# A change to a kernel

A Trainium2 kernel in raw Bass. Each change is traced through the code before it is run; then its result is given, and at the end why.

## The inputs

From the reference program:

~~~python
kernel_name = 'mk_macaron_d1_jaxref_r8_3c3bdf'
~~~

The reference program's inputs, by name, type and shape:

~~~text
L0_attn_x: float32 [1, 1024, 256]
L0_attn_Wq: float32 [256, 256]
L0_attn_bq: float32 [256]
L0_attn_Wk: float32 [256, 64]
L0_attn_bk: float32 [64]
L0_attn_Wv: float32 [256, 64]
L0_attn_bv: float32 [64]
L0_attn_Wo: float32 [256, 256]
L0_attn_bo: float32 [256]
L0_ffn_gate_w: float32 [16, 256]
L0_ffn_sgate_w: float32 [1, 256]
L0_ffn_w13: float32 [16, 352, 256]
L0_ffn_w2: float32 [16, 256, 176]
L0_ffn_shared_gate_up_w: float32 [1408, 256]
L0_ffn_shared_down_w: float32 [256, 704]
~~~

## The kernel

This version passes the check below.

~~~python
import concourse.bass as bass
from concourse import mybir
from contextlib import ExitStack
F32, F16, BF16 = mybir.dt.float32, mybir.dt.float16, mybir.dt.bfloat16
ALU, ACT, AX = mybir.AluOpType, mybir.ActivationFunctionType, mybir.AxisListType
P = 128
T, D = 1024, 256
TT = T // P
KC = D // P
NE, FE, FS = 16, 176, 704
TOPK = 4
FEXP = NE * FE
MX = FEXP // P
MT = -(-(FEXP + FS) // P)
WC = 3 * D
NG = NE + 1
NC = 2
CH = T // NC
TPC = TT // NC
NH, NKV, HD = 32, 8, 8
GQ = NH // NKV
QW, KW = NH * HD, NKV * HD
QKV = QW + 2 * KW
ROW = 32
GLO = P // ROW
GHI = NKV // GLO
EPS = 1e-5
WS = 64.0
NEG = -1.0e30
SCALE = HD ** -0.5
RING = 3
LEAD = (0.0, 0.0, 0.0, 0.0)
ORDER = (3, 7, 6, 5, 4, 2, 1, 0)
RINGED = ("pj", "kx", "q1", "m", "q2", "f1", "f2b", "f3")
def coefficient_spans():
    spans = []
    for m in range(MT):
        f0 = m * P
        if m < MX:
            e = f0 // FE
            cut = min(P, (e + 1) * FE - f0)
            nxt = e + 1
        else:
            e, cut, nxt = NE, P, NE
        if cut == P:
            cut, nxt = P // 2, e
        spans.append([(m, 0, cut, e), (m, cut, P - cut, nxt)])
    return spans
def attention_schedule():
    PE, DVE, ACTE, POOL = range(4)
    streams = [[], [], [], []]
    for t in range(TT):
        streams[1] += [("pj", t), ("sp", t), ("kx", t)]
    k = 0
    for i, t in enumerate(ORDER):
        streams[0].append(("q1", i))
        for h in range(NH):
            for kc in range(t // 4 + 1):
                streams[0].append(("m", k, i, h, kc))
                k += 1
        streams[0] += [("mx", i), ("q2", i)]
    n, last = 0, None
    for i, t in enumerate(ORDER):
        for g in range(GHI):
            for kt in range(t + 1):
                streams[3] += [("st", n, pair, 2 * i + g, g, kt, i) for pair in range(2)]
                if last:
                    streams[3].append(("pv",) + last)
                    if last[3] == ORDER[last[4]]:
                        streams[3].append(("o", last[1]))
                last = (n, 2 * i + g, g, kt, i)
                n += 1
        streams[2] += [("f1", 2 * i), ("f1", 2 * i + 1), ("f2a", i), ("f2b", i), ("f3", i)]
    streams[3] += [("pv",) + last, ("o", last[1])]
    def work(e):
        kind, t = e[0], e[1]
        if kind == "pj":
            return [(PE, 1.0), (DVE, 0.8), (POOL, 3.0)], [("sp", t - 2)]
        if kind == "sp":
            return [(ACTE, 0.9), (DVE, 0.7)], [("pj", t)]
        if kind == "kx":
            return [(PE, 0.15), (ACTE, 1.1)], [("sp", t)]
        if kind == "q1":
            return [(PE, 0.5), (ACTE, 1.0)], [("kx", ORDER[t])]
        if kind == "m":
            cols = min(4, ORDER[e[2]] + 1 - 4 * e[4]) * P
            return [(PE, 0.06 + cols / 2400), (DVE, 0.07 + cols / 960)], [("q1", e[2])]
        if kind == "mx":
            return [(DVE, 0.6)], []
        if kind == "q2":
            return [(PE, 0.5), (ACTE, 1.0)], [("mx", t), ("last_st", t - 2)]
        if kind == "st":
            diag = e[5] == ORDER[e[6]]
            return [(PE, 0.9 if diag else 0.45), (ACTE, 0.95)], [("q2", e[6]), ("st", e[1] - 1, e[2])]
        if kind == "pv":
            return [(PE, 1.4)], [("st", t, 1), ("o", e[2] - 1)] + [("pj", e[4])]
        if kind == "o":
            return [(ACTE, 0.55)], [("last_pv", t), ("f1", t - 2)]
        if kind == "f1":
            return [(PE, 0.5), (DVE, 0.9)], [("o", t), ("f2a", t // 2 - 1)]
        if kind == "f2a":
            return [(ACTE, 0.3), (DVE, 0.4)], [("f1", 2 * t + 1)]
        if kind == "f2b":
            return [(PE, 0.25), (ACTE, 0.55)], [("f2a", t)]
        return [(PE, 0.7), (DVE, 0.4)], [("f2b", t)]
    free, done, ring, events, at = [0.0] * 4, {}, [0.0] * RING, [], [0] * 4
    def start(e):
        ops, after = work(e)
        begin = free[ops[0][0]]
        for a in after:
            if min(x for x in a[1:2]) < 0:
                continue
            if a not in done:
                return None
            begin = max(begin, done[a])
        if e[0] in RINGED:
            begin = max(begin, ring[0])
        return begin
    while any(at[i] < len(streams[i]) for i in range(4)):
        ready = [(b, i) for i in range(4) if at[i] < len(streams[i])
                 for b in [start(streams[i][at[i]])] if b is not None]
        _, i, begin = min((b - LEAD[i], i, b) for b, i in ready)
        e = streams[i][at[i]]
        at[i] += 1
        now = begin
        for engine, cost in work(e)[0]:
            now = max(now, free[engine]) + cost
            free[engine] = now
            now += 0.15
        done[e if e[0] != "st" else e[:3]] = now
        if e[0] == "pv" and e[4] == ORDER[e[5]]:
            done[("last_pv", e[2])] = now
        if e[0] == "st" and e[2:3] + e[4:6] == (1, GHI - 1, ORDER[e[6]]):
            done[("last_st", e[6])] = now
        if e[0] in RINGED:
            ring = ring[1:] + [now]
        events.append(e)
    return events
def build(nc, x_in, w_in, gate_in, qkvo_in, bias_in, rope_in, ident_in, mask_in, out, stages=3):
    ctx = ExitStack()
    with ctx:
        def sb(name, shape, dt):
            return ctx.enter_context(nc.sbuf_tensor(name, shape, dt))
        def sem(name):
            return ctx.enter_context(nc.semaphore(name))
        psum = ctx.enter_context(nc.psum_tensor("psum", [P, 8 * 512], F32))
        bank = [psum[:, 512 * i:512 * (i + 1)] for i in range(8)]
        coef_dram = [nc.dram_tensor(f"coef_dram{f}", (NG, T), F32).ap() for f in range(2)]
        x_res = sb("x_res", [P, TT, D], F32)
        xT = sb("xT", [P, 2, KC, T], F16)
        W_hi = sb("W_hi", [P, MT, WC], F16)
        W_lo = sb("W_lo", [P, MT, WC], F16)
        gate_f = sb("gate_f", [P, KC, NG], F32)
        gate_h = sb("gate_h", [P, 2, KC, NG], F16)
        qkvo_h = sb("qkvo_h", [P, 2, KC, QKV + D], F16)
        bias = sb("bias", [P, QKV + D], F32)
        rope = sb("rope", [P, 2, TT, HD], F32)
        ident = sb("ident", [P, P], F32)
        ident16 = sb("ident16", [P, P], F16)
        identb = sb("identb", [P, P], BF16)
        maskf = sb("maskf", [P, 2, P], F32)
        maskb = sb("maskb", [P, 2, P], BF16)
        w_stage = sb("w_stage", [P, 2, WC], F32)
        R1 = sb("R1", [P, 4096], F32)
        R2 = sb("R2", [P, 4096], F32)
        xn = R1[:, 0:2048].rearrange("p (t d) -> p t d", t=TT)
        x_hl = R1[:, 2048:4096].bitcast(F16).rearrange("p (a t d) -> p a t d", a=2, t=TT)
        v = R1[:, 0:2048].rearrange("p (s c n) -> p s c n", s=2, c=NC)
        hc = R1[:, 2048:3072].rearrange("p (c n) -> p c n", c=NC)
        sg = R1[:, 3072:4096].rearrange("p (c n) -> p c n", c=NC)
        hT = R2[:, 0:2048].bitcast(F16).rearrange("p (a s n) -> p a s n", a=2, s=2)
        C = R2[:, 2048:4096].rearrange("p (s n) -> p s n", s=2)
        qaug = R2[:, :].bitcast(F16).rearrange("p (t h r) -> p t h r", t=TT, r=ROW)
        prob = R1[:, :].rearrange("p (s g n) -> p s g n", s=2, g=GLO)
        kT = sb("kT", [P, NKV, T], F16)
        qkvo_f = kT[:, :, :].rearrange("p g n -> p (g n)").bitcast(F32)[:, 0:KC * (QKV + D)]\
            .rearrange("p (k n) -> p k n", k=KC)
        kaug = sb("kaug", [P, TT, NKV, ROW], F16)
        vals = sb("vals", [P, TT, NKV, 32], F32)
        qkv = sb("qkv", [P, 2, QKV], F32)
        rot_a = sb("rot_a", [P, 2, QW + KW], F32)
        rot_b = sb("rot_b", [P, QW + KW], F32)
        qT1 = sb("qT1", [P, 2, GHI * GQ, P], F16)
        qT2 = sb("qT2", [P, 2, GHI * GQ, P], F16)
        m_part = sb("m_part", [P, NH, 2], F32)
        m_row = sb("m_row", [P, NH], F32)
        oT = sb("oT", [P, 2, 512], F32)
        o_rs = sb("o_rs", [P, 2, GQ, GLO], F32)
        o_tok = sb("o_tok", [P, D], F32)
        o_hl = sb("o_hl", [P, 2, D], F16)
        oTT = sb("oTT", [P, 2, KC, P], F16)
        st = sb("st", [P, TT, 6], F32)
        mv = sb("mv", [P, TT, 2], F32)
        sd = sb("sd", [P, TT], F32)
        rs = sb("rs", [P, TT], F32)
        lg = sb("lg", [P, TT, NG], F32)
        mx = sb("mx", [P, TT], F32)
        ex = sb("ex", [P, TT, NG], F32)
        den = sb("den", [P, TT, 2], F32)
        rden = sb("rden", [P, TT, 2], F32)
        pr = sb("pr", [P, TT, NE + TOPK], F32)
        top = sb("top", [P, TT, 8], F32)
        rest = sb("rest", [P, TT, NE + TOPK], F32)
        cf = sb("cf", [P, TT, NG], F32)
        cT = sb("cT", [NG, T], F32)
        s_x = [sem(f"s_x{t}") for t in range(TT)]
        s_const = sem("s_const")
        s_qkvo = sem("s_qkvo")
        s_w = [sem(f"s_w{i}") for i in range(2)]
        s_dve = sem("s_dve")
        s_pool = sem("s_pool")
        s_whi = sem("s_whi")
        s_wlo = sem("s_wlo")
        s_ghi = sem("s_ghi")
        s_glo = sem("s_glo")
        s_var = sem("s_var")
        s_sd = sem("s_sd")
        s_xn = sem("s_xn")
        s_xh = sem("s_xh")
        s_xl = sem("s_xl")
        s_xps = sem("s_xps")
        s_xT = sem("s_xT")
        s_lg = sem("s_lg")
        s_d = sem("s_d")
        s_ex = sem("s_ex")
        s_cf = sem("s_cf")
        s_cps = sem("s_cps")
        s_cT = sem("s_cT")
        s_cdram = sem("s_cdram")
        s_C = [sem(f"s_C{i}") for i in range(2)]
        s_gu = [sem(f"s_gu{c}") for c in range(NC)]
        s_sg = [sem(f"s_sg{c}") for c in range(NC)]
        s_v = [sem(f"s_v{c}") for c in range(NC)]
        s_hc = [sem(f"s_hc{c}") for c in range(NC)]
        s_hhi = [sem(f"s_hhi{c}") for c in range(NC)]
        s_hlo = [sem(f"s_hlo{c}") for c in range(NC)]
        s_y = [sem(f"s_y{c}") for c in range(NC)]
        s_res = sem("s_res")
        s_ident = sem("s_ident")
        s_out = sem("s_out")
        s_qkvo_h = sem("s_qkvo_h")
        s_qkvo_l = sem("s_qkvo_l")
        s_ready = sem("s_ready")
        s_xb = sem("s_xb")
        s_vals = sem("s_vals")
        s_rot = sem("s_rot")
        s_qkhi = sem("s_qkhi")
        s_qklo = sem("s_qklo")
        s_fill = [sem(f"s_fill{i}") for i in range(RING)]
        s_free = [sem(f"s_free{i}") for i in range(RING)]
        s_m = sem("s_m")
        s_st = sem("s_st")
        s_exp = sem("s_exp")
        s_pv = sem("s_pv")
        s_oT = sem("s_oT")
        s_ohi = sem("s_ohi")
        s_olo = sem("s_olo")
        N_CONST = 5 * 16
        events = attention_schedule()
        turn = {e: n for n, e in enumerate(e for e in events if e[0] in RINGED)}
        last_m = {e[2]: e for e in events if e[0] == "m"}
        ring_bank = [bank[4], bank[5], bank[7]]
        unit_end = {e[2]: e[1] + 1 for e in events if e[0] == "pv"}
        def filled(eng, e):
            eng.wait_ge(s_fill[turn[e] % RING], turn[e] // RING + 1)
            return ring_bank[turn[e] % RING]
        def taken(eng, e):
            eng.wait_ge(s_free[turn[e] % RING], turn[e] // RING + 1)
        def free_of(e):
            return s_free[turn[e] % RING]
        block = ctx.enter_context(nc.Block())
        @block.sync
        def _(sp):
            xv = x_in.rearrange("(t p) d -> t p d", p=P)
            for t in range(TT):
                sp.dma_start(x_res[:, t, :], xv[t]).then_inc(s_x[t], 16)
            sp.dma_start(gate_f[:], gate_in).then_inc(s_const, 16)
            sp.dma_start(ident[:], ident_in).then_inc(s_const, 16)
            sp.dma_start(maskf[:], mask_in).then_inc(s_const, 16)
            sp.dma_start(bias[:], bias_in).then_inc(s_const, 16)
            sp.dma_start(rope[:], rope_in).then_inc(s_const, 16)
            sp.dma_start(qkvo_f, qkvo_in).then_inc(s_qkvo, 16)
            def coefficients(f):
                sp.wait_ge(s_cT, 2 * (f + 1))
                sp.dma_start(coef_dram[f], cT[:]).then_inc(s_cdram, 16)
                sp.wait_ge(s_cdram, 16 * (f + 1))
                for m, pair in enumerate(coefficient_spans()):
                    M = f * MT + m
                    if M >= 2:
                        sp.wait_ge(s_hc[0], M - 1)
                        sp.wait_ge(s_hc[1], M - 1)
                    for _, p0, n, e in pair:
                        sp.dma_start(C[p0:p0 + n, m % 2, :],
                                     coef_dram[f][e:e + 1, :].to_broadcast([n, T])).then_inc(s_C[m % 2], 16)
            coefficients(0)
            if stages == 3:
                coefficients(1)
            ov = out.rearrange("(t p) d -> p t d", p=P)
            for b in range(4):
                sp.wait_ge(s_res, {1: b + 1, 2: 4, 3: 4 + b + 1}[stages])
                if stages == 2:
                    taken(sp, ('f3', ORDER.index(2 * b)))
                    taken(sp, ('f3', ORDER.index(2 * b + 1)))
                sp.dma_start(ov[:, 2 * b:2 * b + 2, :], x_res[:, 2 * b:2 * b + 2, :]).then_inc(s_out, 16)
            sp.wait_ge(s_out, 64)
        @block.gpsimd
        def _(pool):
            def weighted(f, m, j, c):
                M = f * MT + m
                pool.wait_ge(s_v[c], M + 1)
                pool.wait_ge(s_C[j], 32 * (M // 2 + 1) if isinstance(M, int) else 16 * (M - j) + 32)
                if not isinstance(M, int) or M >= 1:
                    pool.wait_ge(s_hlo[c], M)
                nc.gpsimd.tensor_tensor(hc[:, c, :], v[:, j, c, :], C[:, j, c * CH:(c + 1) * CH],
                                        ALU.mult).then_inc(s_hc[c], 1)
            def constants():
                pool.wait_ge(s_qkvo_l, 1)
                nc.gpsimd.memset(kT[:, :, :].rearrange("p g n -> p (g n)").bitcast(F32), 0.0)
                nc.gpsimd.memset(kaug[:], 0.0)
                nc.gpsimd.memset(vals[:], 0.0).then_inc(s_pool, 1)
                pool.wait_ge(s_pool, 1)
                nc.gpsimd.memset(kaug[:, :, :, 24:26], 1.0)
                nc.gpsimd.memset(vals[:, :, :, HD:HD + 1], 1.0).then_inc(s_ready, 1)
            def ffn(f, between=None):
                def step(s, j):
                    for c in range(NC):
                        weighted(f, s - 1, 1 - j, c)
                step(1, 1)
                step(2, 0)
                if between:
                    between()
                step(3, 1)
                with pool.Fori(2, MT // 2 - 1) as i:
                    step(2 * i, 0)
                    step(2 * i + 1, 1)
                step(MT - 2, 0)
                step(MT - 1, 1)
                for c in range(NC):
                    weighted(f, MT - 1, 1, c)
            ffn(0, constants)
            if stages == 1:
                return
            for c in range(NC):
                pool.wait_ge(s_y[c], MT)
            nc.gpsimd.memset(qaug[:, :, :, 24:32], 0.0).then_inc(s_ready, 1)
            for t in range(TT):
                taken(pool, ("pj", t))
                if t >= 2:
                    pool.wait_ge(s_qklo, t - 1)
                x = qkv[:, t % 2, 0:QW + KW].rearrange("p (h n e) -> p h n e", n=HD // 2, e=2)
                cos = rope[:, 0, t, :].unsqueeze(1).to_broadcast([P, NH + NKV, HD])
                sin = rope[:, 1, t, :].rearrange("p (n e) -> p n e", e=2).unsqueeze(1)\
                    .to_broadcast([P, NH + NKV, HD // 2, 2])
                ra = rot_a[:, t % 2, :]
                nc.gpsimd.tensor_tensor(ra.rearrange("p (h d) -> p h d", d=HD),
                                        qkv[:, t % 2, 0:QW + KW].rearrange("p (h d) -> p h d", d=HD),
                                        cos, ALU.mult)
                nc.gpsimd.tensor_tensor(rot_b[:].rearrange("p (h n e) -> p h n e", n=HD // 2, e=2),
                                        x[:, :, :, ::-1], sin, ALU.mult).then_inc(s_pool, 1)
                pool.wait_ge(s_pool, 2 + t)
                nc.gpsimd.tensor_tensor(ra, ra, rot_b[:], ALU.add).then_inc(s_rot, 1)
                pool.wait_ge(s_rot, t + 1)
                if t == 0:
                    pool.wait_ge(s_xn, 2 * TT)
                nc.gpsimd.tensor_tensor(x_res[:, t, :], x_res[:, t, :], bias[:, QKV:QKV + D],
                                        ALU.add).then_inc(s_xb, 1)
                pool.wait_ge(s_xb, t + 1)
            if stages == 3:
                ffn(1)
        @block.scalar
        def _(act):
            def load_weights(m, j):
                if not isinstance(m, int) or m >= 2:
                    act.wait_ge(s_wlo, m - 1)
                src = w_in[m] if isinstance(m, int) else w_in[bass.ds(m, 1), :, :].rearrange("o p n -> p (o n)")
                act.dma_start(w_stage[:, j, :], src).then_inc(s_w[j], 16)
            def weights_high(m, j):
                act.wait_ge(s_w[j], 16 * (m // 2 + 1) if isinstance(m, int) else 8 * (m - j) + 16)
                nc.scalar.activation(W_hi[:, m, :], w_stage[:, j, :], ACT.Copy, scale=WS).then_inc(s_whi, 1)
            def layer_norm(r):
                act.wait_ge(s_var, r + 1)
                nc.scalar.activation(sd[:], mv[:, :, 1], ACT.Sqrt).then_inc(s_sd, 1)
                def evacuate(t):
                    act.wait_ge(s_xps, r * TT + t + 1)
                    ps = bank[t % 4][:, 0:256].bitcast(F16).rearrange("p (a k n) -> p a k n", a=2, k=KC)
                    nc.scalar.activation(xT[:, :, :, t * P:(t + 1) * P], ps, ACT.Copy).then_inc(s_xT, 1)
                for t in range(TT):
                    act.wait_ge(s_xn, r * TT + t + 1)
                    nc.scalar.activation(x_hl[:, 0, t, :], xn[:, t, :], ACT.Copy).then_inc(s_xh, 1)
                    if t >= 1:
                        evacuate(t - 1)
                evacuate(TT - 1)
            def silu(f, m, c):
                M = f * MT + m
                act.wait_ge(s_gu[c], M + 1)
                if not isinstance(M, int) or M >= 1:
                    act.wait_ge(s_v[c], M)
                nc.scalar.activation(sg[:, c, :], bank[c][:, :], ACT.Silu, scale=1.0 / WS).then_inc(s_sg[c], 1)
            def high(f, m, j, c):
                M = f * MT + m
                act.wait_ge(s_hc[c], M + 1)
                if not isinstance(M, int) or M >= 2:
                    act.wait_ge(s_y[c], M - 1)
                nc.scalar.activation(hT[:, 0, j, c * CH:(c + 1) * CH], hc[:, c, :], ACT.Copy).then_inc(s_hhi[c], 1)
            def ffn(f):
                act.wait_ge(s_d, f + 1)
                nc.scalar.activation(ex[:], lg[:], ACT.Exp).then_inc(s_ex, 1)
                def step(s, j):
                    if f == 0 and (not isinstance(s, int) or s + 2 < MT):
                        load_weights(s + 2, j)
                    if f == 0 and (not isinstance(s, int) or s + 1 < MT):
                        weights_high(s + 1, 1 - j)
                    for c in range(NC):
                        silu(f, s, c)
                        if not isinstance(s, int) or s >= 2:
                            high(f, s - 1, 1 - j, c)
                step(0, 0)
                step(1, 1)
                for h in range(2):
                    act.wait_ge(s_cps, 2 * f + h + 1)
                    nc.scalar.activation(cT[:, h * 512:(h + 1) * 512], bank[7 - h][0:NG, :],
                                         ACT.Copy).then_inc(s_cT, 1)
                for c in range(NC):
                    high(f, 0, 0, c)
                step(2, 0)
                step(3, 1)
                with act.Fori(2, MT // 2 - 1) as i:
                    step(2 * i, 0)
                    step(2 * i + 1, 1)
                step(MT - 2, 0)
                step(MT - 1, 1)
                for c in range(NC):
                    high(f, MT - 1, 1, c)
            load_weights(0, 0)
            load_weights(1, 1)
            act.wait_ge(s_const, N_CONST)
            nc.scalar.activation(gate_h[:, 0], gate_f[:], ACT.Copy, scale=WS).then_inc(s_ghi, 1)
            weights_high(0, 0)
            layer_norm(0)
            act.wait_ge(s_qkvo, 16)
            nc.scalar.activation(qkvo_h[:, 0], qkvo_f, ACT.Copy, scale=WS).then_inc(s_qkvo_h, 1)
            ffn(0)
            if stages == 1:
                return
            layer_norm(1)
            for e in events:
                kind, t = e[0], e[1]
                if kind == "sp":
                    act.wait_ge(s_rot, t + 1)
                    if t == 0:
                        act.wait_ge(s_ready, 2)
                    q = rot_a[:, t % 2, 0:QW].rearrange("p (h d) -> p h d", d=HD).unsqueeze(2)
                    k = rot_a[:, t % 2, QW:QW + KW].rearrange("p (h d) -> p h d", d=HD).unsqueeze(2)
                    nc.scalar.activation(qaug[:, t].rearrange("p h (a d) -> p h a d", d=HD)[:, :, 0:4:2, :],
                                         q.to_broadcast([P, NH, 2, HD]), ACT.Copy)
                    nc.scalar.activation(kaug[:, t].rearrange("p h (a d) -> p h a d", d=HD)[:, :, 0:2, :],
                                         k.to_broadcast([P, NKV, 2, HD]), ACT.Copy).then_inc(s_qkhi, 1)
                elif kind == "kx":
                    ps = filled(act, e)[:, 0:P].bitcast(F16).rearrange("p (a n) -> p a n", a=GHI)
                    for g in range(GLO):
                        rows = slice(ROW * g, ROW * (g + 1))
                        ins = nc.scalar.activation(kT[rows, g:NKV:GLO, t * P:(t + 1) * P], ps[rows], ACT.Copy)
                    ins.then_inc(free_of(e), 1)
                elif kind in ("q1", "q2"):
                    ps = filled(act, e)
                    dst = qT1 if kind == "q1" else qT2
                    nc.scalar.activation(dst[:, t % 2].rearrange("p a n -> p (a n)"), ps.bitcast(F16),
                                         ACT.Copy).then_inc(free_of(e), 1)
                elif kind == "st":
                    n, pair = e[1], e[2]
                    act.wait_ge(s_st, 2 * n + pair + 1)
                    if n >= 2:
                        act.wait_ge(s_pv, n - 1)
                    nc.scalar.activation(prob[:, n % 2, 2 * pair:2 * pair + 2, :].rearrange("p g n -> p (g n)"),
                                         psum[:, 1024 * pair:1024 * (pair + 1)], ACT.Exp,
                                         scale=SCALE).then_inc(s_exp, 1)
                elif kind == "o":
                    u = t
                    act.wait_ge(s_pv, unit_end[u])
                    if u >= 2:
                        taken(act, ("f1", u - 2))
                    nc.scalar.activation(oT[:, u % 2, :], bank[6], ACT.Copy).then_inc(s_oT, 1)
                elif kind == "f2a":
                    taken(act, ("f1", 2 * t))
                    taken(act, ("f1", 2 * t + 1))
                    nc.scalar.activation(o_hl[:, 0], o_tok[:], ACT.Copy).then_inc(s_ohi, 1)
                elif kind == "f2b":
                    ps = filled(act, e)
                    nc.scalar.activation(oTT[:, :, :, :].rearrange("p a k n -> p (a k n)"),
                                         ps[:, 0:256].bitcast(F16), ACT.Copy).then_inc(free_of(e), 1)
            if stages == 3:
                layer_norm(2)
                ffn(1)
        @block.vector
        def _(dve):
            chain = [0]
            def link(ins):
                chain[0] += 1
                ins.then_inc(s_dve, 1)
                dve.wait_ge(s_dve, chain[0])
            def layer_norm(r):
                for t in range(TT):
                    if r == 0:
                        dve.wait_ge(s_x[t], 16)
                    elif r == 1:
                        dve.wait_ge(s_res, t // 2 + 1)
                    else:
                        taken(dve, ("f3", ORDER.index(t)))
                    ins = nc.vector.bn_stats(st[:, t, :], x_res[:, t, :])
                link(ins)
                for t in range(TT):
                    ins = nc.vector.bn_aggr(mv[:, t, :], st[:, t, :])
                link(ins)
                nc.vector.tensor_scalar(mv[:, :, 1], mv[:, :, 1], EPS, None, ALU.add).then_inc(s_var, 1)
                dve.wait_ge(s_sd, r + 1)
                link(nc.vector.reciprocal(rs[:], sd[:]))
                def low(t):
                    dve.wait_ge(s_xh, r * TT + t + 1)
                    nc.vector.tensor_tensor(x_hl[:, 1, t, :], xn[:, t, :], x_hl[:, 0, t, :],
                                            ALU.subtract).then_inc(s_xl, 1)
                for t in range(TT):
                    nc.vector.tensor_scalar(xn[:, t, :], x_res[:, t, :], mv[:, t, 0:1], rs[:, t:t + 1],
                                            ALU.subtract, ALU.mult).then_inc(s_xn, 1)
                    if t >= 1:
                        low(t - 1)
                low(TT - 1)
            def router(f):
                dve.wait_ge(s_lg, f + 1)
                link(nc.vector.tensor_scalar(lg[:], bank[6][:, 0:TT * NG].rearrange("p (t e) -> p t e", t=TT),
                                             1.0 / WS, None, ALU.mult))
                link(nc.vector.tensor_reduce(mx[:], lg[:, :, 0:NE], axis=AX.X, op=ALU.max))
                nc.vector.tensor_tensor(lg[:, :, 0:NE], lg[:, :, 0:NE],
                                        mx[:, :].unsqueeze(2).to_broadcast([P, TT, NE]), ALU.subtract)
                nc.vector.tensor_scalar(lg[:, :, NE:NG], lg[:, :, NE:NG], -1.0, None, ALU.mult).then_inc(s_d, 1)
                dve.wait_ge(s_ex, f + 1)
                nc.vector.tensor_reduce(den[:, :, 0:1], ex[:, :, 0:NE], axis=AX.X, op=ALU.add)
                link(nc.vector.tensor_scalar(den[:, :, 1:2], ex[:, :, NE:NG], 1.0, None, ALU.add))
                link(nc.vector.reciprocal(rden[:], den[:]))
                nc.vector.tensor_tensor(pr[:, :, 0:NE], ex[:, :, 0:NE],
                                        rden[:, :, 0:1].to_broadcast([P, TT, NE]), ALU.mult)
                link(nc.vector.tensor_copy(cf[:, :, NE:NG], rden[:, :, 1:2]))
                for t in range(TT):
                    ins = nc.vector.max(top[:, t, :], pr[:, t, :])
                link(ins)
                link(nc.vector.memset(top[:, :, TOPK:8], -1.0))
                for t in range(TT):
                    ins = nc.vector.match_replace(out=rest[:, t, :], in_to_replace=top[:, t, :],
                                                  in_values=pr[:, t, :], imm_value=0.0)
                link(ins)
                nc.vector.tensor_tensor(cf[:, :, 0:NE], pr[:, :, 0:NE], rest[:, :, 0:NE],
                                        ALU.subtract).then_inc(s_cf, 1)
            def weights_low(m, j):
                dve.wait_ge(s_whi, m + 1)
                nc.vector.scalar_tensor_tensor(out=W_lo[:, m, :], in0=w_stage[:, j, :], scalar=WS,
                                               in1=W_hi[:, m, :], op0=ALU.mult,
                                               op1=ALU.subtract).then_inc(s_wlo, 1)
            def gated(f, m, j, c):
                M = f * MT + m
                dve.wait_ge(s_sg[c], M + 1)
                if not isinstance(M, int) or M >= 2:
                    dve.wait_ge(s_hc[c], M - 1)
                nc.vector.scalar_tensor_tensor(out=v[:, j, c, :], in0=bank[2 + c][:, :], scalar=1.0 / WS,
                                               in1=sg[:, c, :], op0=ALU.mult, op1=ALU.mult).then_inc(s_v[c], 1)
            def low(f, m, j, c):
                M = f * MT + m
                dve.wait_ge(s_hhi[c], M + 1)
                nc.vector.tensor_tensor(hT[:, 1, j, c * CH:(c + 1) * CH], hc[:, c, :],
                                        hT[:, 0, j, c * CH:(c + 1) * CH], ALU.subtract).then_inc(s_hlo[c], 1)
            def ffn(f):
                router(f)
                def step(s, j):
                    if f == 0 and (not isinstance(s, int) or s + 1 < MT):
                        weights_low(s + 1, 1 - j)
                    for c in range(NC):
                        gated(f, s, j, c)
                        if not isinstance(s, int) or s >= 2:
                            low(f, s - 1, 1 - j, c)
                step(0, 0)
                step(1, 1)
                if f == 0:
                    dve.wait_ge(s_qkvo_h, 1)
                    nc.vector.scalar_tensor_tensor(out=qkvo_h[:, 1], in0=qkvo_f, scalar=WS, in1=qkvo_h[:, 0],
                                                   op0=ALU.mult, op1=ALU.subtract).then_inc(s_qkvo_l, 1)
                for c in range(NC):
                    low(f, 0, 0, c)
                step(2, 0)
                step(3, 1)
                with dve.Fori(2, MT // 2 - 1) as i:
                    step(2 * i, 0)
                    step(2 * i + 1, 1)
                step(MT - 2, 0)
                step(MT - 1, 1)
                for c in range(NC):
                    low(f, MT - 1, 1, c)
                for b in range(4):
                    dve.wait_ge(s_y[b // 2], (f + 1) * MT)
                    xr = x_res[:, 2 * b:2 * b + 2, :]
                    nc.vector.scalar_tensor_tensor(out=xr, in0=bank[4 + b][:, :].rearrange("p (t d) -> p t d", t=2),
                                                   scalar=0.5 / WS, in1=xr, op0=ALU.mult,
                                                   op1=ALU.add).then_inc(s_res, 1)
            dve.wait_ge(s_const, N_CONST)
            nc.vector.tensor_copy(ident16[:], ident[:])
            nc.vector.tensor_copy(identb[:], ident[:])
            nc.vector.memset(pr[:, :, NE:NE + TOPK], -1.0)
            nc.vector.tensor_copy(maskb[:], maskf[:]).then_inc(s_ident, 1)
            layer_norm(0)
            dve.wait_ge(s_ghi, 1)
            nc.vector.scalar_tensor_tensor(out=gate_h[:, 1], in0=gate_f[:], scalar=WS, in1=gate_h[:, 0],
                                           op0=ALU.mult, op1=ALU.subtract).then_inc(s_glo, 1)
            weights_low(0, 0)
            ffn(0)
            if stages == 1:
                return
            layer_norm(1)
            for e in events:
                kind, t = e[0], e[1]
                if kind == "pj":
                    ps = filled(dve, e)
                    if t >= 2:
                        dve.wait_ge(s_rot, t - 1)
                    nc.vector.scalar_tensor_tensor(out=qkv[:, t % 2, :], in0=ps[:, 0:QKV], scalar=1.0 / WS,
                                                   in1=bias[:, 0:QKV], op0=ALU.mult,
                                                   op1=ALU.add).then_inc(free_of(e), 1)
                    taken(dve, e)
                    if t == 0:
                        dve.wait_ge(s_ready, 1)
                    nc.vector.tensor_copy(vals[:, t, :, 0:HD],
                                          qkv[:, t % 2, QW + KW:QKV].rearrange("p (h d) -> p h d", d=HD)
                                          ).then_inc(s_vals, 1)
                elif kind == "sp":
                    dve.wait_ge(s_qkhi, t + 1)
                    q = rot_a[:, t % 2, 0:QW].rearrange("p (h d) -> p h d", d=HD)
                    k = rot_a[:, t % 2, QW:QW + KW].rearrange("p (h d) -> p h d", d=HD)
                    nc.vector.tensor_tensor(qaug[:, t, :, HD:2 * HD], q, qaug[:, t, :, 0:HD], ALU.subtract)
                    nc.vector.tensor_tensor(kaug[:, t, :, 2 * HD:3 * HD], k, kaug[:, t, :, 0:HD],
                                            ALU.subtract).then_inc(s_qklo, 1)
                elif kind == "m":
                    _, k, i, h, kc = e
                    t = ORDER[i]
                    ps = filled(dve, e)
                    n = min(4, t + 1 - 4 * kc) * P
                    nc.vector.tensor_reduce(m_part[:, h, kc:kc + 1], ps[:, 0:n], axis=AX.X,
                                            op=ALU.max).then_inc(free_of(e), 1)
                elif kind == "mx":
                    i, t = t, ORDER[t]
                    taken(dve, last_m[i])
                    if t >= 4:
                        link(nc.vector.tensor_tensor(m_row[:], m_part[:, :, 0], m_part[:, :, 1], ALU.max))
                    else:
                        link(nc.vector.tensor_copy(m_row[:], m_part[:, :, 0]))
                    link(nc.vector.tensor_scalar(qaug[:, t, :, 24], m_row[:], -1.0, None, ALU.mult))
                    nc.vector.scalar_tensor_tensor(out=qaug[:, t, :, 25], in0=m_row[:], scalar=-1.0,
                                                   in1=qaug[:, t, :, 24], op0=ALU.mult,
                                                   op1=ALU.subtract).then_inc(s_m, 1)
                    dve.wait_ge(s_m, i + 1)
                elif kind == "f1":
                    u = t
                    ps = filled(dve, e).rearrange("p (j g r) -> p j g r", j=GQ, g=GLO)
                    if u >= 2:
                        taken(dve, ("f1", u - 2))
                    link(nc.vector.reciprocal(o_rs[:, u % 2], ps[:, :, :, HD]))
                    if u % 2 == 0 and u >= 2:
                        dve.wait_ge(s_olo, u // 2)
                    o = o_tok[:, (u % 2) * P:(u % 2 + 1) * P].rearrange("p (g j d) -> p j g d", g=GLO, j=GQ)
                    nc.vector.tensor_tensor(o, ps[:, :, :, 0:HD],
                                            o_rs[:, u % 2].unsqueeze(3).to_broadcast([P, GQ, GLO, HD]),
                                            ALU.mult).then_inc(free_of(e), 1)
                elif kind == "f2a":
                    dve.wait_ge(s_ohi, t + 1)
                    nc.vector.tensor_tensor(o_hl[:, 1], o_tok[:], o_hl[:, 0], ALU.subtract).then_inc(s_olo, 1)
                elif kind == "f3":
                    ps = filled(dve, e)
                    t = ORDER[t]
                    dve.wait_ge(s_xb, t + 1)
                    nc.vector.scalar_tensor_tensor(out=x_res[:, t, :], in0=ps[:, 0:D], scalar=1.0 / WS,
                                                   in1=x_res[:, t, :], op0=ALU.mult,
                                                   op1=ALU.add).then_inc(free_of(e), 1)
            if stages == 3:
                layer_norm(2)
                ffn(1)
        @block.tensor
        def _(pe):
            def split_product(o, stat, mov, k_parts, first=True, last=True, **kw):
                n = 0
                for k in range(k_parts):
                    for a, b in ((0, 0), (0, 1), (1, 0)):
                        ins = nc.tensor.matmul(o, stat(a, k), mov(b, k), start=first and n == 0,
                                               stop=last and n == 3 * k_parts - 1, **kw)
                        n += 1
                return ins
            def layer_norm(r):
                for t in range(TT):
                    pe.wait_ge(s_xl, r * TT + t + 1)
                    if t >= 4:
                        pe.wait_ge(s_xT, r * TT + t - 3)
                    ps = bank[t % 4][:, 0:256].bitcast(F16)
                    for a in range(2):
                        for k in range(KC):
                            q = a * KC + k
                            ins = nc.tensor.transpose(ps[:, q * P:(q + 1) * P],
                                                      x_hl[:, a, t, k * P:(k + 1) * P], ident16[:])
                    ins.then_inc(s_xps, 1)
            def gate_up(f, m, c):
                M = f * MT + m
                if f == 0:
                    pe.wait_ge(s_wlo, m + 1)
                if not isinstance(M, int) or M >= 1:
                    pe.wait_ge(s_v[c], M)
                parts = (W_hi, W_lo)
                for u in range(2):
                    ins = split_product(
                        bank[2 * u + c][:, :],
                        lambda a, k: parts[a][:, m, (2 * u + k) * P:(2 * u + k + 1) * P],
                        lambda b, k: xT[:, b, k, c * CH:(c + 1) * CH], KC)
                ins.then_inc(s_gu[c], 1)
            def down(f, m, j, c, first=False, last=False):
                M = f * MT + m
                pe.wait_ge(s_hlo[c], M + 1)
                parts = (W_hi, W_lo)
                for t in range(c * TPC, (c + 1) * TPC):
                    o = bank[4 + t // 2][:, (t % 2) * D:(t % 2 + 1) * D]
                    ins = split_product(o, lambda a, k: hT[:, a, j, t * P:(t + 1) * P],
                                        lambda b, k: parts[b][:, m, 2 * D:3 * D], 1,
                                        first=first and t % 2 == 0, last=last, skip_group_check=True)
                ins.then_inc(s_y[c], 1)
            def ffn(f):
                for t in range(TT):
                    pe.wait_ge(s_xT, f * 2 * TT + t + 1)
                    if f == 0 and t == 0:
                        pe.wait_ge(s_glo, 1)
                    ins = split_product(bank[6][:, t * NG:(t + 1) * NG],
                                        lambda a, k: xT[:, a, k, t * P:(t + 1) * P],
                                        lambda b, k: gate_h[:, b, k, :], KC)
                ins.then_inc(s_lg, 1)
                def step(s, j, **kw):
                    for c in range(NC):
                        gate_up(f, s, c)
                        if not isinstance(s, int) or s >= 2:
                            down(f, s - 2, j, c, **kw)
                step(0, 0)
                step(1, 1)
                pe.wait_ge(s_cf, f + 1)
                for t in range(TT):
                    ins = nc.tensor.transpose(bank[7 - t // 4][0:NG, (t % 4) * P:(t % 4 + 1) * P],
                                              cf[:, t, :], ident[:])
                    if t % 4 == 3:
                        ins.then_inc(s_cps, 1)
                for c in range(NC):
                    gate_up(f, 2, c)
                    if c == 0:
                        pe.wait_ge(s_cT, 2 * (f + 1))
                    down(f, 0, 0, c, first=True)
                step(3, 1)
                with pe.Fori(2, MT // 2 - 1) as i:
                    step(2 * i, 0)
                    step(2 * i + 1, 1)
                step(MT - 2, 0)
                step(MT - 1, 1)
                for c in range(NC):
                    down(f, MT - 2, 0, c)
                for c in range(NC):
                    down(f, MT - 1, 1, c, last=True)
            pe.wait_ge(s_ident, 1)
            layer_norm(0)
            ffn(0)
            if stages == 1:
                return
            layer_norm(1)
            for e in events:
                kind, t = e[0], e[1]
                if kind in RINGED:
                    k = turn[e]
                    out_bank, full = ring_bank[k % RING], s_fill[k % RING]
                    if k >= RING:
                        pe.wait_ge(s_free[k % RING], k // RING)
                if kind == "pj":
                    pe.wait_ge(s_xT, TT + t + 1)
                    split_product(out_bank[:, 0:QKV], lambda a, k: xT[:, a, k, t * P:(t + 1) * P],
                                  lambda b, k: qkvo_h[:, b, k, 0:QKV], KC).then_inc(full, 1)
                elif kind == "kx":
                    pe.wait_ge(s_qklo, t + 1)
                    ps = out_bank[:, 0:P].bitcast(F16)
                    for a in range(GHI):
                        ins = nc.tensor.transpose(ps[:, a * P:(a + 1) * P],
                                                  kaug[:, t, GLO * a:GLO * (a + 1), :].rearrange("p h r -> p (h r)"),
                                                  ident16[:])
                    ins.then_inc(full, 1)
                elif kind in ("q1", "q2"):
                    i, t = t, ORDER[t]
                    if kind == "q2":
                        pe.wait_ge(s_m, i + 1)
                    else:
                        taken(pe, ("kx", t))
                    ps = out_bank.bitcast(F16)
                    for q in range(GHI * GQ):
                        ins = nc.tensor.transpose(ps[:, q * P:(q + 1) * P],
                                                  qaug[:, t, GLO * q:GLO * (q + 1), :].rearrange("p h r -> p (h r)"),
                                                  ident16[:])
                    ins.then_inc(full, 1)
                elif kind == "m":
                    _, k, i, h, kc = e
                    t = ORDER[i]
                    if (h, kc) == (0, 0):
                        taken(pe, ("q1", i))
                    g = h // (GQ * GLO) * GLO + h % GLO
                    n = min(4, t + 1 - 4 * kc) * P
                    diag = kc == t // 4
                    if diag:
                        nc.tensor.matmul(out_bank[:, n - P:n], identb[:], maskb[:, 0, :],
                                         start=True, stop=False, skip_group_check=True)
                    nc.tensor.matmul(out_bank[:, 0:n], qT1[:, i % 2, h // GLO, :],
                                     kT[:, g, kc * 512:kc * 512 + n], start=not diag, stop=True,
                                     skip_group_check=diag).then_inc(full, 1)
                elif kind == "st":
                    _, n, pair, u, gh, kt, i = e
                    t = ORDER[i]
                    if n >= 1:
                        pe.wait_ge(s_exp, 2 * (n - 1) + pair + 1)
                    if kt == 0 and pair == 0:
                        taken(pe, ("q2", i))
                    for gl in (2 * pair, 2 * pair + 1):
                        ins = nc.tensor.matmul(bank[gl], kT[:, gh * GLO + gl, kt * P:(kt + 1) * P],
                                               qT2[:, i % 2, gh * GQ:(gh + 1) * GQ, :], start=True, stop=kt != t)
                        if kt == t:
                            ins = nc.tensor.matmul(bank[gl].rearrange("p (j n) -> p j n", j=GQ), identb[:],
                                                   maskb[:, 1, :].unsqueeze(1).to_broadcast([P, GQ, P]),
                                                   start=False, stop=True)
                    ins.then_inc(s_st, 1)
                elif kind == "pv":
                    _, n, u, gh, kt, i = e
                    t = ORDER[i]
                    pe.wait_ge(s_exp, 2 * n + 2)
                    if kt == 0:
                        pe.wait_ge(s_vals, t + 1)
                    if kt == 0 and u >= 1:
                        pe.wait_ge(s_oT, u)
                    for gl in range(GLO):
                        ins = nc.tensor.matmul(bank[6][32 * gl:32 * (gl + 1), :], vals[:, kt, gh * GLO + gl, :],
                                               prob[:, n % 2, gl, :], start=kt == 0, stop=kt == t)
                    ins.then_inc(s_pv, 1)
                elif kind == "f1":
                    u = t
                    pe.wait_ge(s_oT, u + 1)
                    for j in range(GQ):
                        ins = nc.tensor.transpose(out_bank[:, j * P:(j + 1) * P], oT[:, u % 2, j * P:(j + 1) * P],
                                                  ident[:])
                    ins.then_inc(full, 1)
                elif kind == "f2b":
                    pe.wait_ge(s_olo, t + 1)
                    ps = out_bank[:, 0:256].bitcast(F16)
                    for a in range(2):
                        for k in range(KC):
                            q = a * KC + k
                            ins = nc.tensor.transpose(ps[:, q * P:(q + 1) * P], o_hl[:, a, k * P:(k + 1) * P],
                                                      ident16[:])
                    ins.then_inc(full, 1)
                elif kind == "f3":
                    taken(pe, ("f2b", t))
                    split_product(out_bank[:, 0:D], lambda a, k: oTT[:, a, k, :],
                                  lambda b, k: qkvo_h[:, b, k, QKV:QKV + D], KC).then_inc(full, 1)
            if stages == 3:
                layer_norm(2)
                ffn(1)
def kernel(L0_attn_x, L0_attn_Wq, L0_attn_bq, L0_attn_Wk, L0_attn_bk, L0_attn_Wv, L0_attn_bv, L0_attn_Wo,
           L0_attn_bo, L0_ffn_gate_w, L0_ffn_sgate_w, L0_ffn_w13, L0_ffn_w2, L0_ffn_shared_gate_up_w,
           L0_ffn_shared_down_w, stages=3):
    import numpy as np
    import concourse.bacc as bacc
    from concourse.bass_utils import run_bass_kernel_spmd
    nc, arrays, shape = program_and_arrays(np, bacc, L0_attn_x, L0_attn_Wq, L0_attn_bq, L0_attn_Wk, L0_attn_bk,
                                           L0_attn_Wv, L0_attn_bv, L0_attn_Wo, L0_attn_bo, L0_ffn_gate_w,
                                           L0_ffn_sgate_w, L0_ffn_w13, L0_ffn_w2, L0_ffn_shared_gate_up_w,
                                           L0_ffn_shared_down_w, stages)
    r = run_bass_kernel_spmd(nc, [arrays], core_ids=[0])
    return r.results[0]["out_dram"].reshape(shape)
def program_and_arrays(np, bacc, x, Wq, bq, Wk, bk, Wv, bv, Wo, bo, gate_w, sgate_w, w13, w2, sgu, sdn, stages=3):
    f32 = np.float32
    x, Wq, bq, Wk, bk, Wv, bv, Wo, bo, gate_w, sgate_w, w13, w2, sgu, sdn = (
        np.asarray(a) for a in (x, Wq, bq, Wk, bk, Wv, bv, Wo, bo, gate_w, sgate_w, w13, w2, sgu, sdn))
    def lhs(rows):
        full = np.zeros((MT * P, D), f32)
        full[:len(rows)] = rows
        return full.reshape(MT, P, KC, P).transpose(0, 3, 2, 1).reshape(MT, P, D)
    gate_rows = np.concatenate([w13[:, :FE].reshape(FEXP, D), sgu[:FS]])
    up_rows = np.concatenate([w13[:, FE:].reshape(FEXP, D), sgu[FS:]])
    down = np.zeros((MT * P, D), f32)
    down[:FEXP + FS] = np.concatenate([w2.transpose(0, 2, 1).reshape(FEXP, D), sdn.T])
    w = np.concatenate([lhs(gate_rows), lhs(up_rows), down.reshape(MT, P, D)], axis=2)
    gates = np.concatenate([gate_w, sgate_w]).T.reshape(KC, P, NG).transpose(1, 0, 2)
    order = np.arange(QW).reshape(GHI, GLO, GQ, HD).transpose(0, 2, 1, 3).reshape(-1)
    qkvo = np.concatenate([Wq[:, order], Wk, Wv, Wo], axis=1).reshape(KC, P, QKV + D).transpose(1, 0, 2)
    biases = np.broadcast_to(np.concatenate([bq[order], bk, bv, bo]), (P, QKV + D))
    inv = (f32(1.0) / np.power(f32(10000.0), np.arange(0, HD, 2, dtype=f32) / f32(HD))).astype(f32)
    ang = np.repeat(np.outer(np.arange(T, dtype=f32), inv).astype(f32), 2, axis=1)
    sign = np.tile(np.array([-1.0, 1.0], f32), HD // 2)
    rope = np.stack([np.cos(ang), np.sin(ang) * sign]).astype(f32).reshape(2, TT, P, HD).transpose(2, 0, 1, 3)
    ident = np.eye(P, dtype=f32)
    after = np.triu(np.full((P, P), NEG, f32), 1)
    mask = np.stack([after, after.T], axis=1)
    arrays = {"x_dram": x.reshape(T, D), "w_dram": w, "gate_dram": gates, "qkvo_dram": qkvo, "bias_dram": biases,
              "rope_dram": rope, "ident_dram": ident, "mask_dram": mask}
    arrays = {k: np.ascontiguousarray(a) for k, a in arrays.items()}
    nc = bacc.Bacc("TRN2", target_bir_lowering=False, num_devices=1)
    aps = [nc.dram_tensor(k, a.shape, F32, kind="ExternalInput").ap() for k, a in arrays.items()]
    out = nc.dram_tensor("out_dram", (T, D), F32, kind="ExternalOutput").ap()
    build(nc, *aps, out, stages=stages)
    return nc, arrays, x.shape
~~~

## The check

Each version is built for the chip and then run in the instruction-level simulator with its race detector on. The run must end, and the outputs must be finite and agree with the reference within bounds. A version can fail by a data race, a semaphore race, a deadlock, NaN or inf, wrong values, a read of memory that it has not written, or a refusal by the build. The simulator fills memory that was never written with NaN and refuses most reads of bytes that still belong to an earlier tile.

## Change 1, to the kernel above

~~~diff
--- before.py
+++ after.py
@@ -49,8 +49,8 @@
 def attention_schedule():
     PE, DVE, ACTE, POOL = range(4)
     streams = [[], [], [], []]
-    for t in range(TT):
-        streams[1] += [("pj", t), ("sp", t), ("kx", t)]
+    for t in range(-2, TT):
+        streams[1] += [("sp", t)] * (t >= 0) + [("pj", t + 2)] * (t + 2 < TT) + [("kx", t)] * (t >= 0)
     k = 0
     for i, t in enumerate(ORDER):
         streams[0].append(("q1", i))
@@ -75,7 +75,7 @@
     def work(e):
         kind, t = e[0], e[1]
         if kind == "pj":
-            return [(PE, 1.0), (DVE, 0.8), (POOL, 3.0)], [("sp", t - 2)]
+            return [(PE, 1.0), (DVE, 1.2), (POOL, 1.8)], [("sp", t - 2)]
         if kind == "sp":
             return [(ACTE, 0.9), (DVE, 0.7)], [("pj", t)]
         if kind == "kx":
@@ -179,7 +179,7 @@
         vals = sb("vals", [P, TT, NKV, 32], F32)
         qkv = sb("qkv", [P, 2, QKV], F32)
         rot_a = sb("rot_a", [P, 2, QW + KW], F32)
-        rot_b = sb("rot_b", [P, QW + KW], F32)
+        rot_b = sb("rot_b", [P, 2, QW + KW], F32)
         qT1 = sb("qT1", [P, 2, GHI * GQ, P], F16)
         qT2 = sb("qT2", [P, 2, GHI * GQ, P], F16)
         m_part = sb("m_part", [P, NH, 2], F32)
@@ -243,6 +243,7 @@
         s_ready = sem("s_ready")
         s_xb = sem("s_xb")
         s_vals = sem("s_vals")
+        s_swap = sem("s_swap")
         s_rot = sem("s_rot")
         s_qkhi = sem("s_qkhi")
         s_qklo = sem("s_qklo")
@@ -347,24 +348,18 @@
                 taken(pool, ("pj", t))
                 if t >= 2:
                     pool.wait_ge(s_qklo, t - 1)
-                x = qkv[:, t % 2, 0:QW + KW].rearrange("p (h n e) -> p h n e", n=HD // 2, e=2)
                 cos = rope[:, 0, t, :].unsqueeze(1).to_broadcast([P, NH + NKV, HD])
-                sin = rope[:, 1, t, :].rearrange("p (n e) -> p n e", e=2).unsqueeze(1)\
-                    .to_broadcast([P, NH + NKV, HD // 2, 2])
                 ra = rot_a[:, t % 2, :]
                 nc.gpsimd.tensor_tensor(ra.rearrange("p (h d) -> p h d", d=HD),
                                         qkv[:, t % 2, 0:QW + KW].rearrange("p (h d) -> p h d", d=HD),
-                                        cos, ALU.mult)
-                nc.gpsimd.tensor_tensor(rot_b[:].rearrange("p (h n e) -> p h n e", n=HD // 2, e=2),
-                                        x[:, :, :, ::-1], sin, ALU.mult).then_inc(s_pool, 1)
+                                        cos, ALU.mult).then_inc(s_pool, 1)
                 pool.wait_ge(s_pool, 2 + t)
-                nc.gpsimd.tensor_tensor(ra, ra, rot_b[:], ALU.add).then_inc(s_rot, 1)
-                pool.wait_ge(s_rot, t + 1)
-                if t == 0:
-                    pool.wait_ge(s_xn, 2 * TT)
+                pool.wait_ge(s_swap, t + 1)
+                nc.gpsimd.tensor_tensor(ra, ra, rot_b[:, t % 2], ALU.add).then_inc(s_rot, 1)
+            pool.wait_ge(s_xn, 2 * TT)
+            for t in range(TT):
                 nc.gpsimd.tensor_tensor(x_res[:, t, :], x_res[:, t, :], bias[:, QKV:QKV + D],
                                         ALU.add).then_inc(s_xb, 1)
-                pool.wait_ge(s_xb, t + 1)
             if stages == 3:
                 ffn(1)
         @block.scalar
@@ -627,6 +622,11 @@
                     nc.vector.tensor_copy(vals[:, t, :, 0:HD],
                                           qkv[:, t % 2, QW + KW:QKV].rearrange("p (h d) -> p h d", d=HD)
                                           ).then_inc(s_vals, 1)
+                    x = qkv[:, t % 2, 0:QW + KW].rearrange("p (h n e) -> p h n e", n=HD // 2, e=2)
+                    sin = rope[:, 1, t, :].rearrange("p (n e) -> p n e", e=2).unsqueeze(1)\
+                        .to_broadcast([P, NH + NKV, HD // 2, 2])
+                    nc.vector.tensor_tensor(rot_b[:, t % 2].rearrange("p (h n e) -> p h n e", n=HD // 2, e=2),
+                                            x[:, :, :, ::-1], sin, ALU.mult).then_inc(s_swap, 1)
                 elif kind == "sp":
                     dve.wait_ge(s_qkhi, t + 1)
                     q = rot_a[:, t % 2, 0:QW].rearrange("p (h d) -> p h d", d=HD)
~~~

### Trace

1. Hunks in order.
- `attention_schedule`: stream 1 becomes pj0, pj1, sp0, pj2, kx0, sp1, pj3, kx1, ..., sp5, pj7, kx5, sp6, kx6, sp7, kx7. This moves the turns of ring banks 4, 5, 7.
- `work("pj")`: modelled costs only.
- `rot_b`: [P, 320] to [P, 2, 320] F32.
- `s_swap`: new semaphore.
- Pool loop: the swapped multiply leaves, the cosine multiply takes the `s_pool` increment, and a wait on `s_swap` enters. The waits on `s_rot` and `s_xb` go. The `x_res` bias adds move to a second loop behind `s_xn`.
- DVE `pj`: gains the sine multiply into `rot_b[:, t % 2]`, incrementing `s_swap`.

2. Space. Growth is 1280 B per partition, and the total is near the limit, so bytes are added. `x_res` and `xT` 16384; `W_hi`, `W_lo` 2 x 28 x 768 x 2 = 86016 (102400); gates 272; `qkvo_h` 5120; `bias` 2560; `rope` 512; identities 1024; masks 1536; `w_stage` 6144 (119568). `R1`, `R2`, `kT` 49152 (168720); `kaug` 4096; `vals` 8192; `qkv` 3072; `rot_a` 2560; `rot_b` 2560 (189200). `qT1`, `qT2` 8192; `m_part`, `m_row` 384; `oT` 4096; `o_rs` 128; `o_tok`, `o_hl`, `oTT` 3072 (205072). Statistics and router tiles from `st` to `cf` 3648; `cT` 4096. Total 212816. The Trainium skill's SBUF page gives 224 KiB less 16 KiB, about 208 KiB or 212992 B. That leaves 176 B, or 128 B if the two 136 B gate tiles round to 160. It fits as printed; what the builder reserves for constants is not shown, so a residual risk stays.

3. Does `rot_b` on DVE overwrite a half the Pool still reads? At t=0,1 each half is fresh. At t=2 DVE has passed `dve.wait_ge(s_rot, t - 1)`, value 1, meaning Pool add 0 finished. At t=7 the value is 6, covering add 5, the last reader of half 1. Closed by that wait, which stands ahead of the qkv write in the same event.

4. Does DVE overwrite `qkv[t % 2]` under a reader? Pool's multiply t-2 finished before add t-2, through `pool.wait_ge(s_pool, 2 + t)`. DVE's own swap t-2 finished through `pool.wait_ge(s_swap, t + 1)` before the same add. `s_rot` at t-1 therefore covers both, and the vals copy precedes the swap on DVE. The new read of fresh qkv follows `taken(dve, e)`, which waits for the qkv write itself. `rope` is read by DVE after its opening wait on `s_const`.

5. Pool counts. `s_pool` is 1 after `constants`, then the multiply at t=0 makes 2 and the wait asks 2; at t=7 it makes 9 and the wait asks 9. `s_swap` reaches 8 and t=7 asks 8. The in-place add reads `ra` after the s_pool wait and `rot_b` after the s_swap wait, so both operands have landed.

6. Removed `pool.wait_ge(s_rot, t + 1)`: what did it order? The next Pool multiply writes the other half of `rot_a`. The one at t+2 waits `s_qklo` at t+1, produced by DVE sp t after ACT's `s_qkhi`, itself after `s_rot`. For t=2: s_qklo 1, from sp0. The reuse remains ordered. The page on GPSIMD warns that cores drift between Pool instructions, but elementwise work stays in its own partitions, so the missing wait exposes no cross-core read.

7. Bias adds. `pool.wait_ge(s_xn, 2 * TT)` asks 16, reached when all eight normalised tiles of layer_norm(1) have read `x_res`; bn_stats came earlier. The eight adds touch disjoint slices. DVE f3 waits `s_xb` at t+1 before its read and write. All increments come from Pool in sequence, with one producer, and f3 needs only the prefix through its tile. The removed `s_xb` wait guarded no overlapping bytes.

8. Deadlock inside stream 1? DVE sp t needs `s_qkhi`, hence `s_rot` t+1, hence swap t and Pool multiply t. Pool at t needs `s_qklo` t-1, from sp t-2. The order sp0, pj2 gives DVE s_qklo=1 before Pool's t=2 wait matters; pj2 waits s_rot 1, from tile 0 alone. At t=7: sp5 precedes pj7. PE kx t asks s_qklo t+1 from the earlier sp t. No edge points to a later event.

9. Does moving the bias adds past all eight rotations create a cycle with f3? Now f3 for i=0 (tile 3) needs `s_xb` 4, which needs Pool through t=7, so it needs pj7 and sp5 earlier in DVE order. If f3(0) preceded pj7 in `events`, DVE would block for ever. So the scheduler must be followed.

10. q1(0) needs kx3, by which point pj5 is already emitted (sp3, pj5, kx3). The 32 m events of i=0 tie with pj6 on PE and ring time, and index 0 wins ties, so pj6 may be held back. After the last m, mx begins at DVE free time, while pj6 begins at PE/ring time, which is earlier, so pj6 goes, then kx4 and sp5. pj7 becomes ready about when sp5 ends.

11. Stream 0 then does mx0 and q2(0) and must stop: q1(1) is tile 7 and needs kx7. So the m flood cannot continue. Stream 3 needs 18 st events at 0.95 on ACT plus pv, o, then stream 2's f1, f2a, f2b before f3(0), roughly 17 units or more; the last two, of n=8, stand before o(1) and need q2(1), hence kx7. Stream 1 has index 1, below 2 and 3, and wins ties. pj7 and sp5 therefore precede f3(0). The suspicion of step 9 closes on the q1 dependence `("kx", ORDER[t])` and the st events of n=8 that stand before o(1).

12. Ring turns. `turn`, `filled`, `taken` and `free_of` are derived from the same `events`, so the new order stays consistent across PE, ACT and DVE. PE waits `s_free[k % RING]` at k // RING, so a bank is rewritten only after its evacuation. Pool may see a larger count than asked, harmless with `wait_ge`.

13. Legality of the new DVE instruction. Output, reversed x and broadcast sin are [P, 40, 4, 2], three free dims. The f1 multiply on DVE already takes three free dims with a broadcast. All operands are F32 in SBUF. The value equals the old Pool product, so the numbers match.

14. Weighing. No ordering fault or cycle was found. The riskiest new access is DVE's write of `rot_b[:, t % 2]`, closed by `dve.wait_ge(s_rot, t - 1)`; the riskiest dependence is f3 on late `s_xb`, closed by the schedule. The remaining doubt is the 128 to 176 B margin in SBUF. The forecast is that it should pass.

Verdict before the run: it passes the check (chance of passing: 84 in 100).

### Result

The version was refused by the build.

~~~text
AssertionError: ran out of SBUF while allocating tensor cT (dt.float32[17, 1024]); need 4096B, have 4064B (base=225280, top=229344)
  line 870, in kernel: nc, arrays, shape = program_and_arrays(np, bacc, L0_attn_x, L0_attn_Wq, L0_attn_bq, L0_attn_Wk, L0_attn_bk,
  line 906, in program_and_arrays: build(nc, *aps, out, stages=stages)
  line 205, in build: cT = sb("cT", [NG, T], F32)
  line 143, in sb: return ctx.enter_context(nc.sbuf_tensor(name, shape, dt))
~~~

## Trying a fix

Step 2 found the fault as its residual risk. The message needs 4096B for `cT` and has 4064B, from base 225280 to top 229344, so 32 B are missing although 128 to 176 B were forecast to remain. The added 1280 B half of `rot_b` tips it. A repair must release 32 B or more; `m_row` can lie in idle `top`.

~~~diff
--- before.py
+++ after.py
@@ -184,5 +184,4 @@
         qT2 = sb("qT2", [P, 2, GHI * GQ, P], F16)
         m_part = sb("m_part", [P, NH, 2], F32)
-        m_row = sb("m_row", [P, NH], F32)
         oT = sb("oT", [P, 2, 512], F32)
         o_rs = sb("o_rs", [P, 2, GQ, GLO], F32)
@@ -201,4 +200,5 @@
         pr = sb("pr", [P, TT, NE + TOPK], F32)
         top = sb("top", [P, TT, 8], F32)
+        m_row = top[:, 0:NH // 8, :].rearrange("p t n -> p (t n)")
         rest = sb("rest", [P, TT, NE + TOPK], F32)
         cf = sb("cf", [P, TT, NG], F32)
~~~

Removing the 128 B tile moves the base of `cT` to 225152, so it ends at 229248, 96 B below the top. The new risk is sharing. Router 0's `match_replace` reads of `top` are linked before attention, and both reads of `m_row` complete before `dve.wait_ge(s_m, i + 1)` lets router 1 reuse it. Both halves of `rot_b` stay. A race or cycle that the refusal hid remains possible, but steps 3 to 11 make it unlikely. Chance of passing: 88 in 100.

The patched version passed the check.

The run confirms that giving `m_row` the bytes of `top` cures the shortage in the build and that the check finds no race or deadlock behind it; the patched version was not run on a chip. The change stays whole and no wait is added. The price is that `top` and `m_row` must stay in separate phases. Updating `m_part[:, :, 0]` in place would be another place to save those bytes.

## Why change 1 failed

The deciding rule is that every tensor, rounded up, must fit under the builder's own top, and it comes from the message; the Trainium skill's SBUF page gives only about 208 KiB usable. Before the change the single `rot_b` of 1280 B protected `cT`: the base would have been 224000, leaving 5344 B, so `cT` fitted with 1248 B spare.

On a chip. The build refuses this version, so no program exists and nothing reaches a chip.

The trace in hindsight. Step 2 went wrong in its conclusion. Its sums are right: 212816 B in all, and 128 B of margin once the gate tiles round to 160. It then wrote "It fits as printed" against a limit of 212992 B, taking 224 KiB less 16 KiB as exact although it had itself called that "about 208 KiB". The builder keeps another 160 B, as inferred from the message, so the margin was -32 B.

The 160 B are not printed in the code. What the step had was a total within 128 B of an approximate limit, in a change that adds 1280 B, and the list ends in one 4096 B tensor. Step 2 named the residual risk, yet step 14 left it as a mere doubt, and the forecast stayed at 84.

The ordering steps 3 to 8 agree with the code, and the patched version keeps those lines. The modelled times in steps 10 and 11 are hand estimates. The refusal stopped the build before any of the order was tested; the patched version then showed that the new order completes in the simulator.

To carry over. When a change doubles a buffer in a nearly full SBUF, add up every tensor with its rounding. Take the builder's own reserve off the approximate 208 KiB before judging the margin; here it was 160 B, as inferred from the message, so a margin of 128 B was refused and the patched version's 256 B was enough.
